# A change to a kernel

A Trainium2 kernel in raw Bass. Each change is traced through the code before it is run; then its result is given, and at the end why.

## The inputs

The reference program's inputs, by name, type and shape:

~~~text
L0_attn_inputs: float32 [32, 256, 128]
L0_attn_Wq: float32 [128, 64]
L0_attn_Wk: float32 [128, 64]
L0_attn_Wg1: float32 [128, 16]
L0_attn_Wg2: float32 [16, 64]
L0_attn_Wv: float32 [128, 128]
L0_attn_Wg: float32 [128, 128]
L0_attn_bg: float32 [128]
L0_attn_Wo: float32 [128, 128]
L0_ffn_router_w: float32 [8, 128]
L0_ffn_w1: float32 [8, 128, 256]
L0_ffn_w2: float32 [8, 256, 128]
~~~

## The kernel

This version passes the check below.

~~~python
from contextlib import ExitStack
import concourse.bass as bass
from concourse import mybir
ALU = mybir.AluOpType
ACT = mybir.ActivationFunctionType
AX_X = mybir.AxisListType.X
F32 = mybir.dt.float32
F16 = mybir.dt.float16
U32 = mybir.dt.uint32
P = 128
TILES = 4
TOK = TILES * P
HEADS, DK, DV = 16, 4, 8
KW = HEADS * DK
SW = HEADS * DK * DV
EXPERTS = 8
FH = 2
GATE_NORM = 16.0
EPS = 1e-5
CQ, CK, CG, CR, CV, CO, CW = 0, 64, 128, 192, 200, 328, 456
def gla_moe_kernel(nc, x, Wq, Wk, Wg1, Wg2, Wv, Wg, bg, Wo, router_w, w1, w2, out):
    blocks = x.shape[0] * x.shape[1] // TOK
    assert blocks % 2 == 0 and blocks >= 8
    xb = x.rearrange("(n s) (c p) d -> n c p s d", s=2, p=P)
    ob = out.rearrange("(n s) (c p) d -> n c p s d", s=2, p=P)
    def pieces(dram, n, tiles):
        return ((dram[n, 0, 0:P - 1], tiles[1:P, 0:TILES:2, :]), (dram[n, 0, P - 1:P], tiles[0:1, 0:TILES:2, :]),
                (dram[n, 1], tiles[:, 1:TILES:2, :]))
    PIECES = 3
    with ExitStack() as ctx:
        def sb(name, shape, dt=F32):
            return ctx.enter_context(nc.sbuf_tensor(name, shape, dt))
        def sem(name):
            return ctx.enter_context(nc.semaphore(name))
        def ps(name):
            return ctx.enter_context(nc.psum_tensor(name, [P, 512], F32))
        h_ps = [ps(f"h_ps{i}") for i in range(4)]
        y_ps = [ps(f"y_ps{i}") for i in range(2)]
        state_ps = ps("state_ps")
        misc_ps = ps("misc_ps")
        wall = sb("wall", [P, CW])
        wall_hi, wall_lo = sb("wall_hi", [P, CW], F16), sb("wall_lo", [P, CW], F16)
        w1_raw, w2_raw = sb("w1_raw", [P, EXPERTS, 256]), sb("w2_raw", [P, EXPERTS, FH, P])
        w1_hi, w1_lo = sb("w1_hi", [P, EXPERTS, 256], F16), sb("w1_lo", [P, EXPERTS, 256], F16)
        w2_hi, w2_lo = sb("w2_hi", [P, EXPERTS, FH, P], F16), sb("w2_lo", [P, EXPERTS, FH, P], F16)
        wo = sb("wo", [P, P])
        wg1_in, wg2_in, router_in = sb("wg1_in", [P, 16]), sb("wg2_in", [16, KW]), sb("router_in", [EXPERTS, P])
        wg1_t = sb("wg1_t", [16, P])
        vmean = sb("vmean", [P, HEADS])
        bg_row, ones_row, bias = sb("bg_row", [1, P]), sb("ones_row", [1, P]), sb("bias", [P, P])
        ident = sb("ident", [P, P])
        tri, first_half, decay_sum = ([sb(f"{n}{i}", [P, P]) for i in range(2)] for n in ("tri", "first_half", "decay_sum"))
        expert_no = sb("expert_no", [P, TILES, EXPERTS])
        minus_half = sb("minus_half", [P, TILES * HEADS])
        x_in = [sb(f"x_in{i}", [P, TILES, P]) for i in range(2)]
        x_res = [sb(f"x_res{i}", [P, TILES, P]) for i in range(2)]
        y_out = [sb(f"y_out{i}", [P, TILES, P]) for i in range(2)]
        acc = [sb(f"acc{i}", [P, TILES, P]) for i in range(2)]
        attn = [sb(f"attn{i}", [P, TOK]) for i in range(2)]
        xt_hi = [sb(f"xt_hi{i}", [P, TOK], F16) for i in range(2)]
        xt_lo = [sb(f"xt_lo{i}", [P, TOK], F16) for i in range(2)]
        proj = [sb(f"proj{i}", [P, TILES, CW]) for i in range(2)]
        q_dec, k_dec, carry_dec = sb("q_dec", [P, TILES, KW]), sb("k_dec", [P, TILES, KW]), sb("carry_dec", [1, 2, KW])
        g_first, carry_half = sb("g_first", [1, 2, KW]), sb("carry_half", [1, 2, KW])
        mix = [sb(f"mix{i}", [P, TILES, EXPERTS]) for i in range(2)]
        stats, moments = sb("stats", [P, TILES, 6]), sb("moments", [P, TILES, 2])
        var_eps, rstd, shift = (sb(n, [P, TILES]) for n in ("var_eps", "rstd", "shift"))
        xn = sb("xn", [P, TILES, P])
        kg_neg, kg_exp, kg_ln, log_g = (sb(n, [P, TILES, KW]) for n in ("kg_neg", "kg_exp", "kg_ln", "log_g"))
        e_pos, e_neg = sb("e_pos", [P, TILES, KW]), sb("e_neg", [P, TILES, KW])
        top, top_no = sb("top", [P, TILES, 8]), sb("top_no", [P, TILES, 8], U32)
        top_nof, gap, gap_t = sb("top_nof", [P, TILES, 8]), sb("gap", [P, TILES]), sb("gap_t", [P, TILES])
        p1, p2 = sb("p1", [P, TILES]), sb("p2", [P, TILES])
        pick1, pick2 = sb("pick1", [P, TILES, EXPERTS]), sb("pick2", [P, TILES, EXPERTS])
        kv = [sb(f"kv{i}", [P, SW]) for i in range(4)]
        carry = [sb(f"carry{i}", [1, SW]) for i in range(2)]
        qs = [sb(f"qs{i}", [P, SW]) for i in range(2)]
        o, o_sq = sb("o", [P, TILES, P]), sb("o_sq", [P, TILES, P])
        o_var, o_r = sb("o_var", [P, TILES * HEADS]), sb("o_r", [P, TILES * HEADS])
        o_ve, o_ln = sb("o_ve", [P, TILES * HEADS]), sb("o_ln", [P, TILES * HEADS])
        gate_in, gate_t, gate = (sb(n, [P, TILES, P]) for n in ("gate_in", "gate_t", "gate"))
        o_n, go = sb("o_n", [P, TILES, P]), sb("go", [P, TILES, P])
        go_t = sb("go_t", [P, TOK])
        sil_t, fin1, fin2 = (sb(n, [P, TOK]) for n in ("sil_t", "fin1", "fin2"))
        h_act = [[sb(f"h_act{i}{f}", [P, TOK]) for f in range(FH)] for i in range(2)]
        h_hi = [[sb(f"h_hi{i}{f}", [P, TOK], F16) for f in range(FH)] for i in range(4)]
        h_lo = [[sb(f"h_lo{i}{f}", [P, TOK], F16) for f in range(FH)] for i in range(4)]
        w_small, w1_loaded, w2_loaded, consts, ones_made = (
            sem("w_small"), sem("w1_loaded"), sem("w2_loaded"), sem("consts"), sem("ones_made"))
        w1_high, w2_high, w1_split, w2_split = sem("w1_high"), sem("w2_high"), sem("w1_split"), sem("w2_split")
        wprep, wprep_pe, split_done = sem("wprep"), sem("wprep_pe"), sem("split_done")
        dve_past = sem("dve_past")
        x_loaded = [sem(f"x_loaded{i}") for i in range(2)]
        res_loaded = [sem(f"res_loaded{i}") for i in range(2)]
        stored = [sem(f"stored{i}") for i in range(2)]
        ln_step, rstd_done, shift_done, xn_done = sem("ln_step"), sem("rstd_done"), sem("shift_done"), sem("xn_done")
        xt_turned, xt_hi_done, xt_lo_done = sem("xt_turned"), sem("xt_hi_done"), sem("xt_lo_done")
        proj_done, proj_copied = sem("proj_done"), sem("proj_copied")
        router_step, gap_done, gap_t_done, mix_done = sem("router_step"), sem("gap_done"), sem("gap_t_done"), sem("mix_done")
        kg_neg_done, kg_exp_done, kg_ln_done, log_g_done = (
            sem("kg_neg_done"), sem("kg_exp_done"), sem("kg_ln_done"), sem("log_g_done"))
        decay_done, e_done, q_done, k_done = sem("decay_done"), sem("e_done"), sem("q_done"), sem("k_done")
        kv_done, state_done, carry_done = sem("kv_done"), sem("state_done"), sem("carry_done")
        kv_joined, decayed = sem("kv_joined"), sem("decayed")
        qs_done, o_done, o_sq_done, o_var_done, o_ve_done, o_ln_done, o_r_done = (
            sem("qs_done"), sem("o_done"), sem("o_sq_done"), sem("o_var_done"), sem("o_ve_done"), sem("o_ln_done"),
            sem("o_r_done"))
        gate_in_done, gate_t_done, gate_done, o_n_done, go_done = (
            sem("gate_in_done"), sem("gate_t_done"), sem("gate_done"), sem("o_n_done"), sem("go_done"))
        go_turned, go_t_done, wo_done, attn_done = sem("go_turned"), sem("go_t_done"), sem("wo_done"), sem("attn_done")
        up_done, gelu_done = sem("up_done"), sem("gelu_done")
        lo_done = [sem(f"lo_done{f}") for f in range(FH)]
        down_done, added = sem("down_done"), sem("added")
        sil_done, fin1_done, fin2_done, out_done = sem("sil_done"), sem("fin1_done"), sem("fin2_done"), sem("out_done")
        PROJ_SLOTS = (0, 1, 4, 5)
        STATE_SLOTS = (0, 2, 3, 4)
        ORDER = (0, 2, 1, 3)
        CONSTS = 6 + EXPERTS + 5 + 3
        def wait(eng, s, value):
            if not isinstance(value, int) or value > 0:
                eng.wait_ge(s, value)
        def proj_bank(n, i):
            return h_ps[i] if isinstance(n, int) and n == 0 else misc_ps
        def phases(eng, phase):
            def run(pair, k, least, most):
                def at(d):
                    i = k + d
                    return (2 * pair + i, pair + i // 2, i % 2) if least <= d <= most else None
                phase(at)
            run(0, -2, 2, 2)
            run(0, -1, 1, 2)
            run(0, 0, 0, 2)
            run(0, 1, -1, 2)
            run(0, 2, -2, 2)
            with eng.Fori(1, blocks // 2 - 2) as pair:
                run(pair, 1, -2, 2)
                run(pair, 2, -2, 2)
            run(0, blocks - 3, -2, 2)
            run(0, blocks - 2, -2, 1)
            run(0, blocks - 1, -2, 0)
            run(0, blocks, -2, -1)
            run(0, blocks + 1, -2, -2)
        block = ctx.enter_context(nc.Block())
        @block.sync
        def _(sp):
            for src, dst in pieces(xb, 0, x_in[0]):
                sp.dma_start(dst, src).then_inc(x_loaded[0], 16)
            for dst, src in ((wall[:, CQ:CQ + KW], Wq), (wall[:, CK:CK + KW], Wk), (wall[:, CV:CV + P], Wv),
                             (wall[:, CO:CO + P], Wg), (wg1_in[:, :], Wg1), (wg2_in[:, :], Wg2),
                             (router_in[:, :], router_w), (wo[:, :], Wo),
                             (bg_row[:, :], bg.rearrange("(a n) -> a n", a=1))):
                sp.dma_start(dst, src).then_inc(w_small, 16)
            sp.dma_start(w1_raw[:, :, :], w1.rearrange("e d f -> d e f")).then_inc(w1_loaded, 16)
            sp.dma_start(w2_raw[:, :, :, :], w2.rearrange("e (h p) d -> p e h d", p=P)).then_inc(w2_loaded, 16)
            def phase(at):
                if at(2) and not (isinstance(at(2)[0], int) and at(2)[0] == 0):
                    n, half, par = at(2)
                    wait(sp, xn_done, n - 1)
                    for src, dst in pieces(xb, n, x_in[par]):
                        sp.dma_start(dst, src).then_inc(x_loaded[par], 16)
                if at(-1):
                    m, mh, mp = at(-1)
                    wait(sp, out_done, m - 1)
                    for src, dst in pieces(xb, m, x_res[mp]):
                        sp.dma_start(dst, src).then_inc(res_loaded[mp], 16)
                if at(-2):
                    b, bh, bp = at(-2)
                    wait(sp, out_done, b + 1)
                    for dst, src in pieces(ob, b, y_out[bp]):
                        sp.dma_start(dst, src).then_inc(stored[bp], 16)
            phases(sp, phase)
            sp.wait_ge(stored[0], 16 * PIECES * (blocks // 2))
            sp.wait_ge(stored[1], 16 * PIECES * (blocks // 2))
        @block.gpsimd
        def _(pool):
            pool.memset(ones_row[:, :], 1.0).then_inc(ones_made, 1)
            made = 0
            for m, v in ((ident, 0.0), (tri[0], 1.0), (tri[1], 1.0), (first_half[0], 1.0), (first_half[1], 1.0),
                         (minus_half, -0.5)):
                pool.memset(m[:, :], v).then_inc(consts, 1)
                made += 1
            for e in range(EXPERTS):
                pool.memset(expert_no[:, :, e:e + 1], float(e)).then_inc(consts, 1)
                made += 1
            pool.wait_ge(consts, made)
            for m, op, base, rows, cols, fill in (
                    (ident, ALU.not_equal, 0, 1, -1, 1.0),
                    (tri[0], ALU.is_ge, 0, -1, 1, 0.0),
                    (tri[1], ALU.is_ge, 0, -1, 1, 0.0),
                    (first_half[0], ALU.is_ge, P // 2, -1, 0, 0.0),
                    (first_half[1], ALU.is_ge, P // 2 - 1, -1, 0, 0.0)):
                pool.affine_select(out=m[:, :], in_=m[:, :], compare_op=op, fill=fill, base=base,
                                   pattern=[[cols, P]], channel_multiplier=rows).then_inc(consts, 1)
                made += 1
            pool.wait_ge(consts, made)
            for rows, v in ((tri[0][0:1, 1:P], 0.0), (tri[0][:, 0:1], 1.0), (first_half[0][0:1, :], 0.0)):
                pool.memset(rows, v).then_inc(consts, 1)
                made += 1
            assert made == CONSTS
            def outer(b, bp, i):
                j = ORDER[i]
                if i == 0:
                    wait(pool, k_done, b + 1)
                    wait(pool, state_done, 4 * b)
                kk = k_dec[:, j, :].rearrange("p (h k a) -> p h k a", h=HEADS, a=1).broadcast_to([P, HEADS, DK, DV])
                vv = proj[bp][:, j, CV:CV + P].rearrange("p (h a v) -> p h a v", h=HEADS, a=1).broadcast_to([P, HEADS, DK, DV])
                pool.tensor_tensor(kv[j][:, :].rearrange("p (h k v) -> p h k v", h=HEADS, k=DK), kk, vv,
                                   ALU.mult).then_inc(kv_done, 1)
            def join(b, s):
                wait(pool, carry_done, 2 * b + s + 1)
                wait(pool, kv_done, 4 * b + 3 + s)
                pool.tensor_tensor(kv[2 * s + 1][0:1, :], kv[2 * s + 1][0:1, :], carry[s][:, :],
                                   ALU.add).then_inc(kv_joined, 1)
            def low(b, e):
                h = h_act[e % 2][1]
                wait(pool, down_done, 8 * b + e - 3)
                wait(pool, gelu_done, 16 * b + 2 * e + 2)
                pool.tensor_tensor(h_lo[e % 4][1][:, :], h[:, :], h_hi[e % 4][1][:, :],
                                   ALU.subtract).then_inc(lo_done[1], 1)
            def phase(at):
                for e in range(EXPERTS):
                    if at(1) and not at(0) and e == 5:
                        pool.wait_ge(w2_high, 1)
                        pool.tensor_tensor(w2_lo[:, :, :, :], w2_raw[:, :, :, :], w2_hi[:, :, :, :],
                                           ALU.subtract).then_inc(w2_split, 1)
                    if at(2) and e == 2:
                        n, half, par = at(2)
                        wait(pool, ln_step, 3 * n + 3)
                        wait(pool, xn_done, n)
                        pool.tensor_tensor(rstd[:, :], var_eps[:, :], minus_half[:, 0:TILES],
                                           ALU.pow).then_inc(rstd_done, 1)
                    if at(0):
                        low(at(0)[0], e)
                    if at(-1) and e < 2:
                        m, mh, mp = at(-1)
                        outer(m, mp, 2 + e)
                    if at(-1) and e in (1, 2):
                        join(m, e - 1)
                    if at(-1) and e == 7:
                        m = at(-1)[0]
                        wait(pool, o_n_done, m + 1)
                        wait(pool, gate_done, m + 1)
                        wait(pool, go_turned, m)
                        pool.tensor_tensor(go[:, :, :], o_n[:, :, :], gate[:, :, :], ALU.mult).then_inc(go_done, 1)
                    if at(-2) and e == 3:
                        m2, _, bp = at(-2)
                        wait(pool, attn_done, m2 + 1)
                        wait(pool, added, 8 * m2 + 8)
                        wait(pool, fin2_done, m2)
                        pool.tensor_tensor(fin1[:, :], acc[bp][:, :, :].rearrange("p t d -> p (t d)"), attn[bp][:, :],
                                           ALU.mult).then_inc(fin1_done, 1)
                    if at(0) and e == 5:
                        b, bh, bp = at(0)
                        wait(pool, gate_done, b)
                        pool.tensor_tensor(gate_in[:, :, :], proj[bp][:, :, CO:CO + P],
                                           bias[:, :].rearrange("p (a n) -> p a n", a=1).broadcast_to([P, TILES, P]),
                                           ALU.add).then_inc(gate_in_done, 1)
                    if at(0) and e == 6:
                        b, bh, bp = at(0)
                        wait(pool, e_done, 3 * b + 3)
                        wait(pool, qs_done, 4 * b)
                        pool.tensor_tensor(k_dec[:, :, :], proj[bp][:, :, CK:CK + KW], e_neg[:, :, :],
                                           ALU.mult).then_inc(k_done, 1)
                        outer(b, bp, 0)
                        pool.tensor_tensor(q_dec[:, :, :], proj[bp][:, :, CQ:CQ + KW], e_pos[:, :, :],
                                           ALU.mult).then_inc(q_done, 1)
                    if at(0) and e == 7:
                        outer(b, bp, 1)
            phases(pool, phase)
        @block.scalar
        def _(act):
            def gelu(b, e):
                for f in range(FH):
                    wait(act, up_done, 16 * b + 2 * e + f + 1)
                    wait(act, down_done, 8 * b + e - 3)
                    wait(act, lo_done[f], 8 * b + e - 1)
                    act.activation(h_hi[e % 4][f][:, :], h_ps[e % 2 * 2 + f][:, :], ACT.Gelu)
                    act.activation(h_act[e % 2][f][:, :], h_ps[e % 2 * 2 + f][:, :], ACT.Gelu).then_inc(gelu_done, 1)
            def exponentials(m, b, n):
                act.preload_act_table_set("natural_log_exp_and_others")
                if m is not None:
                    wait(act, o_ve_done, m + 1)
                    wait(act, o_r_done, m)
                    act.activation(o_ln[:, :], o_ve[:, :], ACT.Ln).then_inc(o_ln_done, 1)
                if n is not None:
                    wait(act, kg_neg_done, n + 1)
                    wait(act, kg_ln_done, n)
                    act.activation(kg_exp[:, :, :], kg_neg[:, :, :], ACT.Exp).then_inc(kg_exp_done, 1)
                if b is not None:
                    wait(act, decay_done, b + 1)
                    wait(act, q_done, b)
                    wait(act, decayed, 2 * b)
                    dec = misc_ps[:, 0:TILES * KW].rearrange("p (t k) -> p t k", t=TILES)
                    act.activation(e_neg[:, :, :], dec, ACT.Exp, scale=-1.0 / GATE_NORM).then_inc(e_done, 1)
                    act.activation(e_pos[:, :, :], dec, ACT.Exp, scale=1.0 / GATE_NORM).then_inc(e_done, 1)
                    act.activation(g_first[:, :, :], log_g[0:1, 1:TILES:2, :], ACT.Exp,
                                   scale=1.0 / GATE_NORM).then_inc(e_done, 1)
                if m is not None:
                    wait(act, o_ln_done, m + 1)
                    wait(act, o_n_done, m)
                    act.activation(o_r[:, :], o_ln[:, :], ACT.Exp, scale=-0.5).then_inc(o_r_done, 1)
                if n is not None:
                    wait(act, kg_exp_done, n + 1)
                    wait(act, log_g_done, n)
                    act.activation(kg_ln[:, :, :], kg_exp[:, :, :], ACT.Ln, bias=1.0).then_inc(kg_ln_done, 1)
            def phase(at):
                for e in range(EXPERTS):
                    if at(1) and not at(0) and e == 0:
                        act.wait_ge(w1_loaded, 16)
                        act.activation(w1_hi[:, :, :], w1_raw[:, :, :], ACT.Copy).then_inc(w1_high, 1)
                    if at(1) and not at(0) and e == 5:
                        act.wait_ge(w2_loaded, 16)
                        act.activation(w2_hi[:, :, :, :], w2_raw[:, :, :, :], ACT.Copy).then_inc(w2_high, 1)
                    if at(2) and e == 4:
                        n, half, par = at(2)
                        wait(act, shift_done, n + 1)
                        wait(act, xt_turned, n)
                        for j in range(TILES):
                            i = act.activation(xn[:, j, :], x_in[par][:, j, :], ACT.Identity, bias=shift[:, j:j + 1],
                                               scale=rstd[:, j:j + 1])
                        i.then_inc(xn_done, 1)
                    if at(-1) and e == 6:
                        m = at(-1)[0]
                        wait(act, o_done, 4 * m + 4)
                        wait(act, o_var_done, m)
                        act.activation(o_sq[:, :, :], o[:, :, :], ACT.Square).then_inc(o_sq_done, 1)
                    if at(2):
                        n, half, par = at(2)
                        if e == 7:
                            wait(act, xt_turned, n + 1)
                            wait(act, up_done, 16 * (n - 1))
                            wait(act, proj_done, 4 * (n - 1))
                            act.activation(xt_hi[par][:, :], misc_ps[:, :], ACT.Copy).then_inc(xt_hi_done, 1)
                    if at(0):
                        b = at(0)[0]
                        gelu(b, e)
                    if at(-2):
                        m2, _, bp = at(-2)
                        if e == 1:
                            wait(act, added, 8 * m2 + 8)
                            wait(act, fin2_done, m2)
                            act.activation(sil_t[:, :], acc[bp][:, :, :].rearrange("p t d -> p (t d)"), ACT.Tanh,
                                           scale=0.5).then_inc(sil_done, 1)
                        if e == 2:
                            wait(act, go_turned, m2 + 1)
                            wait(act, wo_done, m2)
                            act.activation(go_t[:, :], misc_ps[:, :], ACT.Copy).then_inc(go_t_done, 1)
                        if e == 3:
                            wait(act, wo_done, m2 + 1)
                            wait(act, fin1_done, m2 - 1)
                            act.activation(attn[bp][:, :], misc_ps[:, :], ACT.Copy).then_inc(attn_done, 1)
                    if at(-1):
                        m, _, mp = at(-1)
                        if e == 0:
                            wait(act, gate_in_done, m + 1)
                            wait(act, gate_done, m)
                            act.activation(gate_t[:, :, :], gate_in[:, :, :], ACT.Tanh, scale=0.5).then_inc(gate_t_done, 1)
                    if at(1):
                        n, half, par = at(1)
                        if e in PROJ_SLOTS:
                            i = PROJ_SLOTS.index(e)
                            wait(act, proj_done, 4 * n + i + 1)
                            wait(act, kv_done, 4 * (n - 2) + i + 1)
                            if i == 0:
                                wait(act, gate_in_done, n - 1)
                                wait(act, mix_done, n - 1)
                                wait(act, q_done, n - 1)
                                wait(act, log_g_done, n - 1)
                            act.activation(proj[par][:, ORDER[i], :], proj_bank(n, i)[:, 0:CW], ACT.Copy).then_inc(proj_copied, 1)
                        if e == 7:
                            wait(act, gap_done, n + 1)
                            wait(act, router_step, 5 * n - 1)
                            act.activation(gap_t[:, :], gap[:, :], ACT.Tanh, scale=0.5).then_inc(gap_t_done, 1)
                    if e == 6:
                        exponentials(*(at(d)[0] if at(d) else None for d in (-1, 0, 1)))
            phases(act, phase)
        @block.vector
        def _(dve):
            def split_small():
                dve.wait_ge(w_small, 16 * 9)
                dve.tensor_reduce(vmean[:, :], wall[:, CV:CV + P].rearrange("p (h v) -> p h v", v=DV), AX_X,
                                  ALU.add).then_inc(wprep, 1)
                dve.tensor_scalar(wall[:, CK:CK + KW], wall[:, CK:CK + KW], DK ** -0.5, None, ALU.mult).then_inc(wprep, 1)
                dve.wait_ge(wprep_pe, 1)
                dve.tensor_copy(wg1_t[:, :], misc_ps[0:16, 0:P]).then_inc(wprep, 1)
                dve.tensor_copy(wall[:, CR:CR + EXPERTS], misc_ps[:, P:P + EXPERTS]).then_inc(wprep, 1)
                dve.tensor_copy(bias[:, :], misc_ps[:, 2 * P:3 * P]).then_inc(wprep, 1)
                dve.wait_ge(wprep, 5)
                vv = wall[:, CV:CV + P].rearrange("p (h v) -> p h v", v=DV)
                dve.scalar_tensor_tensor(out=vv, in0=vmean[:, :].rearrange("p (h a) -> p h a", a=1).broadcast_to([P, HEADS, DV]),
                                         scalar=-1.0 / DV, in1=vv, op0=ALU.mult, op1=ALU.add).then_inc(wprep, 1)
                dve.wait_ge(wprep_pe, 2)
                dve.tensor_copy(wall[:, CG:CG + KW], misc_ps[:, 3 * P:3 * P + KW]).then_inc(wprep, 1)
                dve.wait_ge(consts, CONSTS)
                for i in range(2):
                    dve.tensor_tensor(decay_sum[i][:, :], tri[i][:, :], first_half[i][:, :], ALU.subtract).then_inc(wprep, 1)
                dve.wait_ge(wprep, 9)
                dve.tensor_copy(wall_hi[:, :], wall[:, :]).then_inc(wprep, 1)
                dve.wait_ge(wprep, 10)
                dve.tensor_tensor(wall_lo[:, :], wall[:, :], wall_hi[:, :], ALU.subtract).then_inc(split_done, 1)
            def layer_norm(n, half, par):
                wait(dve, x_loaded[par], 16 * PIECES * (half + 1))
                wait(dve, ln_step, 3 * n - 1)
                wait(dve, xn_done, n)
                wait(dve, rstd_done, n)
                for j in range(TILES):
                    i = dve.bn_stats(stats[:, j, :], x_in[par][:, j, :])
                i.then_inc(ln_step, 1)
                wait(dve, ln_step, 3 * n + 1)
                dve.sem_inc(dve_past, 1)
                for j in range(TILES):
                    i = dve.bn_aggr(moments[:, j, :], stats[:, j, :])
                i.then_inc(ln_step, 1)
                wait(dve, ln_step, 3 * n + 2)
                dve.tensor_scalar(var_eps[:, :], moments[:, :, 1], EPS, None, ALU.add).then_inc(ln_step, 1)
            def mean_shift(n):
                wait(dve, rstd_done, n + 1)
                wait(dve, xn_done, n)
                dve.scalar_tensor_tensor(out=shift[:, :], in0=moments[:, :, 0], scalar=-1.0, in1=rstd[:, :],
                                         op0=ALU.mult, op1=ALU.mult).then_inc(shift_done, 1)
            def x_low(n, par):
                wait(dve, xt_hi_done, n + 1)
                dve.tensor_tensor(xt_lo[par][:, :], misc_ps[:, :], xt_hi[par][:, :], ALU.subtract).then_inc(xt_lo_done, 1)
            def negative_abs(n, par):
                wait(dve, proj_copied, 4 * n + 4)
                wait(dve, kg_exp_done, n)
                kg = proj[par][:, :, CG:CG + KW]
                dve.scalar_tensor_tensor(out=kg_neg[:, :, :], in0=kg, scalar=-1.0, in1=kg, op0=ALU.mult,
                                         op1=ALU.min).then_inc(kg_neg_done, 1)
            def router(n, par):
                wait(dve, mix_done, n)
                wait(dve, gap_t_done, n)
                dve.sem_inc(dve_past, 1)
                for j in range(TILES):
                    i = dve.max(top[:, j, :], proj[par][:, j, CR:CR + EXPERTS])
                i.then_inc(router_step, 1)
                wait(dve, router_step, 5 * n + 1)
                dve.tensor_tensor(gap[:, :], top[:, :, 1], top[:, :, 0], ALU.subtract).then_inc(gap_done, 1)
                for j in range(TILES):
                    i = dve.max_index(top_no[:, j, :], top[:, j, :], proj[par][:, j, CR:CR + EXPERTS])
                i.then_inc(router_step, 1)
                wait(dve, router_step, 5 * n + 2)
                dve.tensor_copy(top_nof[:, :, :], top_no[:, :, :]).then_inc(router_step, 1)
                wait(dve, router_step, 5 * n + 3)
                for k, pick in enumerate((pick1, pick2)):
                    i = dve.tensor_tensor(pick[:, :, :], expert_no[:, :, :],
                                          top_nof[:, :, k:k + 1].broadcast_to([P, TILES, EXPERTS]), ALU.is_equal)
            def mix_weights(n, par):
                wait(dve, gap_t_done, n + 1)
                dve.tensor_scalar(p1[:, :], gap_t[:, :], -0.5, 0.5, ALU.mult, ALU.add)
                dve.tensor_scalar(p2[:, :], gap_t[:, :], 0.5, 0.5, ALU.mult, ALU.add).then_inc(router_step, 1)
                wait(dve, router_step, 5 * n + 4)
                for pick, pk in ((pick1, p1), (pick2, p2)):
                    i = dve.tensor_tensor(pick[:, :, :], pick[:, :, :],
                                          pk[:, :].rearrange("p (t a) -> p t a", a=1).broadcast_to([P, TILES, EXPERTS]), ALU.mult)
                i.then_inc(router_step, 1)
                wait(dve, router_step, 5 * n + 5)
                wait(dve, added, 8 * (n - 1))
                dve.tensor_tensor(mix[par][:, :, :], pick1[:, :, :], pick2[:, :, :], ALU.add).then_inc(mix_done, 1)
            def log_gate(n, par):
                wait(dve, kg_ln_done, n + 1)
                wait(dve, e_done, 3 * n)
                dve.scalar_tensor_tensor(out=log_g[:, :, :], in0=proj[par][:, :, CG:CG + KW], scalar=0.0,
                                         in1=kg_ln[:, :, :], op0=ALU.min, op1=ALU.subtract).then_inc(log_g_done, 1)
            def carry_decay(b):
                wait(dve, e_done, 3 * b + 3)
                wait(dve, carry_done, 2 * b)
                dve.tensor_tensor(carry_half[:, :, :], e_pos[0:1, 0:TILES:2, :], e_neg[0:1, 1:TILES:2, :],
                                  ALU.mult).then_inc(decayed, 1)
                wait(dve, decayed, 2 * b + 1)
                dve.tensor_tensor(carry_dec[:, :, :], carry_half[:, :, :], g_first[:, :, :],
                                  ALU.mult).then_inc(decayed, 1)
            def carry_on(b, bp, s):
                wait(dve, state_done, 4 * b + s + 1)
                wait(dve, decayed, 2 * b + 2)
                wait(dve, kv_joined, 2 * (b - 1) + s + 1)
                dd = carry_dec[0:1, s, :].rearrange("p (h k a) -> p h k a", h=HEADS, a=1).broadcast_to([1, HEADS, DK, DV])
                dve.tensor_tensor(carry[s][:, :].rearrange("p (h k v) -> p h k v", h=HEADS, k=DK),
                                  state_ps[0:1, :].rearrange("p (h k v) -> p h k v", h=HEADS, k=DK), dd,
                                  ALU.mult).then_inc(carry_done, 1)
            def read_state(b, bp, i):
                j = ORDER[i]
                wait(dve, o_done, 4 * b + i - 1)
                wait(dve, state_done, 4 * b + i + 1)
                wait(dve, q_done, b + 1)
                qq = q_dec[:, j, :].rearrange("p (h k a) -> p h k a", h=HEADS, a=1).broadcast_to([P, HEADS, DK, DV])
                dve.tensor_tensor(qs[i % 2][:, :].rearrange("p (h k v) -> p h k v", h=HEADS, k=DK),
                                  state_ps[:, :].rearrange("p (h k v) -> p h k v", h=HEADS, k=DK), qq,
                                  ALU.mult).then_inc(qs_done, 1)
            def sum_keys(b, bp, i):
                j = ORDER[i]
                wait(dve, qs_done, 4 * b + i + 1)
                if i == 0:
                    wait(dve, o_n_done, b)
                dve.tensor_reduce(o[:, j, :].rearrange("p (h v) -> p h v", h=HEADS),
                                  qs[i % 2][:, :].rearrange("p (h k v) -> p h v k", h=HEADS, k=DK), AX_X,
                                  ALU.add).then_inc(o_done, 1)
            def head_var(b):
                wait(dve, o_sq_done, b + 1)
                wait(dve, o_ln_done, b)
                dve.tensor_reduce(o_var[:, :], o_sq[:, :, :].rearrange("p t (h v) -> p (t h) v", v=DV), AX_X,
                                  ALU.add).then_inc(o_var_done, 1)
                wait(dve, o_var_done, b + 1)
                dve.tensor_scalar(o_ve[:, :], o_var[:, :], 4.0 / DV, 4.0 * EPS, ALU.mult,
                                  ALU.add).then_inc(o_ve_done, 1)
            def gate_silu(b):
                wait(dve, gate_t_done, b + 1)
                wait(dve, go_done, b)
                dve.scalar_tensor_tensor(out=gate[:, :, :], in0=gate_t[:, :, :], scalar=1.0, in1=gate_in[:, :, :],
                                         op0=ALU.add, op1=ALU.mult).then_inc(gate_done, 1)
            def gated(b):
                wait(dve, o_r_done, b + 1)
                wait(dve, go_done, b)
                dve.tensor_tensor(o_n[:, :, :].rearrange("p t (h v) -> p (t h) v", v=DV),
                                  o[:, :, :].rearrange("p t (h v) -> p (t h) v", v=DV),
                                  o_r[:, :].rearrange("p (h a) -> p h a", a=1).broadcast_to([P, TILES * HEADS, DV]),
                                  ALU.mult).then_inc(o_n_done, 1)
            def low(b, e):
                wait(dve, down_done, 8 * b + e - 3)
                wait(dve, gelu_done, 16 * b + 2 * e + 1)
                dve.tensor_tensor(h_lo[e % 4][0][:, :], h_act[e % 2][0][:, :], h_hi[e % 4][0][:, :],
                                  ALU.subtract).then_inc(lo_done[0], 1)
            def add_expert(b, bp, e):
                wait(dve, down_done, 8 * b + e + 1)
                if e == 0:
                    wait(dve, mix_done, b + 1)
                    wait(dve, fin1_done, b - 1)
                else:
                    wait(dve, added, 8 * b + e)
                for j in range(TILES):
                    y, w = y_ps[e % 2][:, j * P:(j + 1) * P], mix[bp][:, j, e:e + 1]
                    if e == 0:
                        i = dve.tensor_scalar(acc[bp][:, j, :], y, w, None, ALU.mult)
                    else:
                        i = dve.scalar_tensor_tensor(out=acc[bp][:, j, :], in0=y, scalar=w, in1=acc[bp][:, j, :],
                                                     op0=ALU.mult, op1=ALU.add)
                i.then_inc(added, 1)
            def finish(b, bh, bp):
                wait(dve, fin1_done, b + 1)
                wait(dve, sil_done, b + 1)
                wait(dve, out_done, b)
                dve.scalar_tensor_tensor(out=fin2[:, :], in0=sil_t[:, :], scalar=1.0, in1=fin1[:, :], op0=ALU.add,
                                         op1=ALU.mult).then_inc(fin2_done, 1)
                wait(dve, fin2_done, b + 1)
                wait(dve, res_loaded[bp], 16 * PIECES * (bh + 1))
                wait(dve, stored[bp], 16 * PIECES * bh)
                dve.scalar_tensor_tensor(out=y_out[bp][:, :, :].rearrange("p t d -> p (t d)"), in0=fin2[:, :],
                                         scalar=0.5, in1=x_res[bp][:, :, :].rearrange("p t d -> p (t d)"),
                                         op0=ALU.mult, op1=ALU.add).then_inc(out_done, 1)
            def phase(at):
                for e in range(EXPERTS):
                    if at(1) and e == 6:
                        negative_abs(at(1)[0], at(1)[2])
                    if at(-1) and e == 6:
                        head_var(at(-1)[0])
                    if at(0) and e >= 4:
                        add_expert(at(0)[0], at(0)[2], e - 4)
                    if at(-1) and e < 4:
                        add_expert(at(-1)[0], at(-1)[2], EXPERTS - 4 + e)
                    if at(0) and e == 7:
                        carry_decay(at(0)[0])
                    if at(2) and e == 7:
                        x_low(at(2)[0], at(2)[2])
                    if at(-1) and e in STATE_SLOTS and e > 0:
                        m, mh, mp = at(-1)
                        i = STATE_SLOTS.index(e)
                        if i < 2:
                            carry_on(m, mp, i)
                        read_state(m, mp, i)
                    if at(0):
                        low(at(0)[0], e)
                    if at(-1) and e == 0:
                        carry_on(at(-1)[0], at(-1)[2], 0)
                        read_state(at(-1)[0], at(-1)[2], 0)
                    if at(0) and e == 1:
                        log_gate(at(0)[0], at(0)[2])
                        mix_weights(at(0)[0], at(0)[2])
                    if at(2) and e == 1:
                        layer_norm(*at(2))
                    if at(2) and e == 3:
                        mean_shift(at(2)[0])
                    if e == 4 and not at(1) and at(2):
                        split_small()
                    if at(-2) and e == 4:
                        finish(*at(-2))
                    if at(-1):
                        m, mh, mp = at(-1)
                        if e in STATE_SLOTS:
                            sum_keys(m, mp, STATE_SLOTS.index(e))
                        if e == 5:
                            gate_silu(m)
                        if e == 7:
                            gated(m)
                    if at(1):
                        n, half, par = at(1)
                        if e == 6:
                            router(n, par)
                        if e == 4 and not at(0):
                            dve.wait_ge(w1_high, 1)
                            dve.tensor_tensor(w1_lo[:, :, :], w1_raw[:, :, :], w1_hi[:, :, :],
                                              ALU.subtract).then_inc(w1_split, 1)
            phases(dve, phase)
        @block.tensor
        def _(pe):
            pe.wait_ge(consts, CONSTS)
            pe.wait_ge(ones_made, 1)
            pe.wait_ge(w_small, 16 * 9)
            pe.transpose(misc_ps[0:16, 0:P], wg1_in[:, :], ident[:, :])
            pe.transpose(misc_ps[:, P:P + EXPERTS], router_in[:, :], ident[0:EXPERTS, 0:EXPERTS])
            pe.matmul(misc_ps[:, 2 * P:3 * P], ones_row[:, :], bg_row[:, :], start=True, stop=True).then_inc(wprep_pe, 1)
            pe.wait_ge(wprep, 5)
            pe.matmul(misc_ps[:, 3 * P:3 * P + KW], wg1_t[:, :], wg2_in[:, :], start=True, stop=True).then_inc(wprep_pe, 1)
            pe.wait_ge(split_done, 1)
            def three(dst, a_hi, a_lo, b_hi, b_lo, start=True, stop=True):
                pe.matmul(dst, a_hi, b_hi, start=start, stop=False)
                pe.matmul(dst, a_hi, b_lo, start=False, stop=False)
                return pe.matmul(dst, a_lo, b_hi, start=False, stop=stop)
            def up(b, bp, e):
                if e == 0:
                    wait(pe, xt_lo_done, b + 1)
                    if isinstance(b, int) and b == 0:
                        pe.wait_ge(w1_split, 1)
                        pe.wait_ge(proj_copied, 4)
                for f in range(FH):
                    wait(pe, gelu_done, 16 * b + 2 * e + f - 3)
                    c = slice(f * P, (f + 1) * P)
                    three(h_ps[e % 2 * 2 + f][:, :], w1_hi[:, e, c], w1_lo[:, e, c], xt_hi[bp][:, :],
                          xt_lo[bp][:, :]).then_inc(up_done, 1)
            def down(b, e):
                if isinstance(b, int) and b == 0 and e == 0:
                    pe.wait_ge(w2_split, 1)
                wait(pe, lo_done[0], 8 * b + e + 1)
                wait(pe, lo_done[1], 8 * b + e + 1)
                wait(pe, added, 8 * b + e - 1)
                for j in range(TILES):
                    c = slice(j * P, (j + 1) * P)
                    for f in range(FH):
                        i = three(y_ps[e % 2][:, c], h_hi[e % 4][f][:, c], h_lo[e % 4][f][:, c], w2_hi[:, e, f, :],
                                  w2_lo[:, e, f, :], start=(f == 0), stop=(f == FH - 1))
                i.then_inc(down_done, 1)
            def project(n, par, i):
                j = ORDER[i]
                if i == 0:
                    wait(pe, xt_lo_done, n + 1)
                elif proj_bank(n, i) is misc_ps:
                    wait(pe, proj_copied, 4 * n + i)
                if i == 2:
                    wait(pe, attn_done, n - 2)
                c = slice(j * P, (j + 1) * P)
                three(proj_bank(n, i)[:, 0:CW], xt_hi[par][:, c], xt_lo[par][:, c], wall_hi[:, :],
                      wall_lo[:, :]).then_inc(proj_done, 1)
            def states(b, i):
                wait(pe, kv_done, 4 * b + i + 1)
                wait(pe, qs_done, 4 * b + i)
                if i < 2:
                    pe.matmul(state_ps[:, :], tri[0][:, :], kv[ORDER[i]][:, :], start=True, stop=True).then_inc(state_done, 1)
                else:
                    if i == 2:
                        wait(pe, carry_done, 2 * b + 2)
                    wait(pe, kv_joined, 2 * b + i - 1)
                    pe.matmul(state_ps[:, :], tri[1][:, :], kv[ORDER[i]][:, :], start=True, stop=True).then_inc(state_done, 1)
            def decay(b, last):
                wait(pe, log_g_done, b + 1)
                if last:
                    wait(pe, attn_done, b - 1)
                else:
                    wait(pe, proj_copied, 4 * b + 8)
                for c in range(2):
                    dst = misc_ps[:, 0:TILES * KW].rearrange("p (t k) -> p t k", k=KW)[:, c:TILES:2, :]
                    i = pe.matmul(dst, decay_sum[c][:, :], log_g[:, c:TILES:2, :], start=True, stop=True)
                i.then_inc(decay_done, 1)
            def phase(at):
                for e in range(EXPERTS):
                    if at(0):
                        b = at(0)[0]
                        up(b, at(0)[2], e)
                    if at(0) and e >= 3:
                        down(b, e - 3)
                    if at(-1) and e < 3:
                        down(at(-1)[0], EXPERTS - 3 + e)
                    if at(-1) and e in STATE_SLOTS:
                        states(at(-1)[0], STATE_SLOTS.index(e))
                    if at(0) and e == 6:
                        decay(b, not at(1))
                    if at(2) and e == 7:
                        n, half, par = at(2)
                        wait(pe, xn_done, n + 1)
                        wait(pe, e_done, 3 * (n - 1))
                        if isinstance(n, int) and n == 1:
                            wait(pe, proj_copied, 4)
                        for j in range(TILES):
                            i = pe.transpose(misc_ps[:, j * P:(j + 1) * P], xn[:, j, :], ident[:, :])
                        i.then_inc(xt_turned, 1)
                    if at(-2):
                        m2 = at(-2)[0]
                        if e == 2:
                            wait(pe, go_done, m2 + 1)
                            if at(1):
                                wait(pe, proj_copied, 4 * m2 + 14)
                            elif at(-1):
                                wait(pe, e_done, 3 * (m2 + 2))
                            else:
                                wait(pe, attn_done, m2)
                            for j in range(TILES):
                                i = pe.transpose(misc_ps[:, j * P:(j + 1) * P], go[:, j, :], ident[:, :])
                            i.then_inc(go_turned, 1)
                        if e == 3:
                            wait(pe, go_t_done, m2 + 1)
                            for j in range(TILES):
                                c = slice(j * P, (j + 1) * P)
                                i = pe.matmul(misc_ps[:, c], go_t[:, c], wo[:, :], start=True, stop=True)
                            i.then_inc(wo_done, 1)
                    if at(1) and e in PROJ_SLOTS:
                        project(at(1)[0], at(1)[2], PROJ_SLOTS.index(e))
            phases(pe, phase)
_INS = ['L0_attn_inputs', 'L0_attn_Wq', 'L0_attn_Wk', 'L0_attn_Wg1', 'L0_attn_Wg2', 'L0_attn_Wv', 'L0_attn_Wg',
        'L0_attn_bg', 'L0_attn_Wo', 'L0_ffn_router_w', 'L0_ffn_w1', 'L0_ffn_w2']
_OUTS = [((32, 256, 128), 'float32')]
def kernel(**inputs):
    import numpy as _np
    import concourse.bacc as _bacc
    from concourse import mybir as _mybir
    from concourse.bass_utils import run_bass_kernel_spmd as _run
    nc = _bacc.Bacc("TRN2", target_bir_lowering=False, num_devices=1)
    arrays, args = {}, []
    for name in _INS:
        a = _np.ascontiguousarray(inputs[name])
        arrays[f"in_{name}_dram"] = a
        args.append(nc.dram_tensor(f"in_{name}_dram", a.shape, _mybir.dt.from_np(a.dtype), kind="ExternalInput").ap())
    for i, (shape, dtype) in enumerate(_OUTS):
        dt = _mybir.dt.from_np(_np.dtype(dtype))
        args.append(nc.dram_tensor(f"out_{i}_dram", shape, dt, kind="ExternalOutput").ap())
    gla_moe_kernel(nc, *args)
    r = _run(nc, [arrays], core_ids=[0])
    got = tuple(r.results[0][f"out_{i}_dram"] for i in range(len(_OUTS)))
    return got[0]
~~~

## The check

Each version is built for the chip and then run in the instruction-level simulator with its race detector on. The run must end, and the outputs must be finite and agree with the reference within bounds. A version can fail by a data race, a semaphore race, a deadlock, NaN or inf, wrong values, a read of memory that it has not written, or a refusal by the build. The simulator fills memory that was never written with NaN and refuses most reads of bytes that still belong to an earlier tile.

## Change 1, to the kernel above

~~~diff
--- before.py
+++ after.py
@@ -112,7 +112,7 @@
         lo_done = [sem(f"lo_done{f}") for f in range(FH)]
         down_done, added = sem("down_done"), sem("added")
         sil_done, fin1_done, fin2_done, out_done = sem("sil_done"), sem("fin1_done"), sem("fin2_done"), sem("out_done")
-        PROJ_SLOTS = (0, 1, 4, 5)
+        PROJ_SLOTS = (0, 4, 5, 6)
         STATE_SLOTS = (0, 2, 3, 4)
         ORDER = (0, 2, 1, 3)
         CONSTS = 6 + EXPERTS + 5 + 3
@@ -371,7 +371,7 @@
                             wait(act, gap_done, n + 1)
                             wait(act, router_step, 5 * n - 1)
                             act.activation(gap_t[:, :], gap[:, :], ACT.Tanh, scale=0.5).then_inc(gap_t_done, 1)
-                    if e == 6:
+                    if e == 6 and (at(-1) or at(1)):
                         exponentials(*(at(d)[0] if at(d) else None for d in (-1, 0, 1)))
             phases(act, phase)
         @block.vector
@@ -610,7 +610,7 @@
             pe.matmul(misc_ps[:, 2 * P:3 * P], ones_row[:, :], bg_row[:, :], start=True, stop=True).then_inc(wprep_pe, 1)
             pe.wait_ge(wprep, 5)
             pe.matmul(misc_ps[:, 3 * P:3 * P + KW], wg1_t[:, :], wg2_in[:, :], start=True, stop=True).then_inc(wprep_pe, 1)
-            pe.wait_ge(split_done, 1)
+            pe.wait_ge(wprep, 7)
             def three(dst, a_hi, a_lo, b_hi, b_lo, start=True, stop=True):
                 pe.matmul(dst, a_hi, b_hi, start=start, stop=False)
                 pe.matmul(dst, a_hi, b_lo, start=False, stop=False)
@@ -640,6 +640,8 @@
                 i.then_inc(down_done, 1)
             def project(n, par, i):
                 j = ORDER[i]
+                if isinstance(n, int) and n == 0:
+                    pe.wait_ge(split_done, 1)
                 if i == 0:
                     wait(pe, xt_lo_done, n + 1)
                 elif proj_bank(n, i) is misc_ps:
~~~

### Trace

1. The hunks.
- Hunk 1: `PROJ_SLOTS` goes from (0, 1, 4, 5) to (0, 4, 5, 6). It moves PE `project` and the ACT copy into `proj`, and touches `misc_ps`, `proj_done`, `proj_copied`, plus every wait on `proj_copied`.
- Hunk 2: `exponentials` at e == 6 is called only if `at(-1) or at(1)`.
- Hunk 3: the PE prologue waits on `wprep >= 7` in place of `split_done >= 1`.
- Hunk 4: `project` for block 0 waits on `split_done >= 1`.

2. Hunk 2. The phases run with (least, most) = (2,2), (1,2), (0,2), (-1,2), (-2,2) repeated, (-2,1), (-2,0), (-2,-1), (-2,-2). The call is dropped only in (2,2) and (-2,-2), where m, b and n are all None and only the table preload was issued. Phase (0,2) has `at(1)` and phase (-2,0) has `at(-1)`, so every block's decay exponentials remain. No increment is lost.

3. Hunks 3 and 4, data. The first PE work after the prologue is the transposes of `xn` into `misc_ps` at e == 7 of phase (2,2). The last prologue read of `misc_ps` is the DVE copy of `misc_ps[:, 3 * P:3 * P + KW]`, the seventh `wprep` increment, so 7 is the right count on the in-order DVE queue. The first PE reader of `wall_hi` and `wall_lo` is `project(0, ...)`, which hunk 4 guards. `decay_sum` is read by `decay(0)`, later on PE than that wait, and `split_done` follows `wait_ge(wprep, 9)`. The data is covered.

4. Hunk 3, semaphore. Can different increments meet `wprep >= 7`? All increments come from DVE in queue order. The sixth and seventh have no `wprep` wait between them, and the eighth and ninth follow with only a `consts` wait. A complaint about the semaphore is possible here but is not shown by the lines.

5. Hunk 1, slot 6 on PE. In one slot the PE order is `up`, `down`, `states`, `decay(b, not at(1))` at e == 6, and finally `project` for `e in PROJ_SLOTS`. With the change, `project(n, par, 3)` sits at e == 6, after `decay`. In a phase with `at(0)` = b and `at(1)` = n = b + 1, `decay` executes:
`wait(pe, proj_copied, 4 * b + 8)`.
Does that count arrive before PE passes this wait?

6. Counting `proj_copied`. ACT increments once per copy, four per block. 4b + 8 = 4(b + 1) + 4 means all four copies of block b + 1. In the passing code the fourth projection was at e == 5, before `decay`, which agrees with the constant.

7. First phases by hand.
- Phase (1,2): `at(0)` is None, so there is no `decay`. PE projects block 0 at e = 0, 4, 5, 6 into `h_ps[0..3]`. ACT copies at e = 0, 4, 5, 6, and the e == 6 copy precedes `exponentials`. DVE `negative_abs(0)` waits on `proj_copied >= 4`, which is met; `kg_neg_done` = 1 then frees `exponentials`. The phase ends with `proj_copied` = 4.
- Phase (0,2): b = 0, n = 1. Projections i = 0, 1, 2 at e = 0, 4, 5 bring `proj_done` to 7 and `proj_copied` to at most 7.
- At e == 6 PE enters `decay(0, False)` and waits on `proj_copied >= 8`.

8. Who gives the eighth increment? The ACT copy at e == 6, i = 3, after `wait(act, proj_done, 4 * n + i + 1)`, that is `proj_done >= 8`. The eighth `proj_done` comes from `project(1, par, 3)`, which PE issues after `decay(0)` in its own stream. PE blocks on ACT, ACT blocks on PE, and no other line increments either semaphore. The cycle holds on every schedule, in the third phase. Middle trips and phase (-2,1) carry the same cycle but are never reached.

9. Does anything fail earlier? The moved projections for block 1 write `misc_ps`. For i = 0, `xt_lo_done >= 2` follows a wait in program order: `x_low(1)` is the last reader of block 1's transposes, and it waits on `xt_hi_done`. For i = 1 and 2, `proj_copied >= 4 * n + i` (5, 6) orders each write after the previous copy. Phase (0,2) has no `at(-2)`, so no `go` or `wo` use of `misc_ps` intervenes. In phase (1,2) the transposes of block 1 keep `wait(pe, proj_copied, 4)`. These accesses stay ordered.

10. Later places, unreached. `wait(pe, proj_copied, 4 * m2 + 14)` at e == 2, with n = m2 + 3, asks for 4n + 2, two copies of block n. The second projection is now at e == 4, after that wait on PE, which is a second cycle in phase (-2,2). No new buffer, operand or space is introduced.

11. Weighing. The cycle of steps 7 and 8 is certain and is met in phase (0,2) at e == 6. The `wprep >= 7` wait comes earlier but gives only a possible semaphore complaint, and its data is ordered. The forecast is a hang, with PE stuck on `proj_copied >= 8` and ACT on `proj_done >= 8`.

Verdict before the run: it deadlocks (chance of passing: 2 in 100).

### Result

The version deadlocked.

~~~text
DeadlockException: Deadlock detected!
simulate(): machine quiescent with 36 timeline(s) still parked — deadlock:
  core 0 I-2252: parked on SemWait { wait: SyncWait { sync_type: semaphore, id: 127, ant_name: Some("proj_copied"), wait_mode: sem_ge_imm, wait_value: Some(8), wait_reg: None }, receive_overhead_ns: 11 }
  core 0 I-294: parked on SemWait { wait: SyncWait { sync_type: semaphore, id: 137, ant_name: Some("e_done"), wait_mode: sem_ge_imm, wait_value: Some(3), wait_reg: None }, receive_overhead_ns: 35 }
  core 0 I-4031: parked on SemWait { wait: SyncWait { sync_type: semaphore, id: 127, ant_name: Some("proj_copied"), wait_mode: sem_ge_imm, wait_value: Some(8), wait_reg: None }, receive_overhead_ns: 29 }
[cut]
~~~

## Trying a fix

Steps 7 and 8 found it: `proj_copied` at 8 parks `decay(0)` and `negative_abs(1)`, and `e_done` at 3 waits behind them. `decay` must follow the fourth projection. Step 10's wait needs `4 * m2 + 13`, and the `attn_done` guard belongs on projection 1.

~~~diff
--- before.py
+++ after.py
@@ -647,5 +647,5 @@
                 elif proj_bank(n, i) is misc_ps:
                     wait(pe, proj_copied, 4 * n + i)
-                if i == 2:
+                if i == 1:
                     wait(pe, attn_done, n - 2)
                 c = slice(j * P, (j + 1) * P)
@@ -683,6 +683,4 @@
                     if at(-1) and e in STATE_SLOTS:
                         states(at(-1)[0], STATE_SLOTS.index(e))
-                    if at(0) and e == 6:
-                        decay(b, not at(1))
                     if at(2) and e == 7:
                         n, half, par = at(2)
@@ -699,5 +697,5 @@
                             wait(pe, go_done, m2 + 1)
                             if at(1):
-                                wait(pe, proj_copied, 4 * m2 + 14)
+                                wait(pe, proj_copied, 4 * m2 + 13)
                             elif at(-1):
                                 wait(pe, e_done, 3 * (m2 + 2))
@@ -715,4 +713,6 @@
                     if at(1) and e in PROJ_SLOTS:
                         project(at(1)[0], at(1)[2], PROJ_SLOTS.index(e))
+                    if at(0) and e == 6:
+                        decay(b, not at(1))
             phases(pe, phase)
 _INS = ['L0_attn_inputs', 'L0_attn_Wq', 'L0_attn_Wk', 'L0_attn_Wg1', 'L0_attn_Wg2', 'L0_attn_Wv', 'L0_attn_Wg',
~~~

The fourth projection now precedes `decay`, and ACT copies it before `exponentials`, so the cycle opens. At slot 2 only one copy of block n exists, which 4 * m2 + 13 counts. Projection 1 then waits for the `attn` copy before it overwrites `misc_ps`; projections 2 and 3 follow it. The remaining risk is a semaphore complaint about `wprep >= 7`, yet its increments are ordered on the DVE queue, so a pass is likely. Chance of passing: 88 in 100.

The patched version passed the check.

The run confirms that the version ends with correct values and no race; it was not run on a chip. The patch cures the cycle and keeps all four hunks. Moving `decay` takes no overlap away: `decay` writes `misc_ps`, and its wait on `4 * b + 8` already held it behind the fourth copy. The new count of 13 and the moved `attn_done` guard were not tested alone. Giving the message's waits to `decay(0)` and `negative_abs(1)` is likely, since the message names no engines.

## Why change 1 failed

The rule comes from the code: an engine cannot pass a wait whose increment depends on an instruction later in its own stream. Before the change the last projection stood in slot 5, ahead of `decay` in slot 6, so the same wait could be met.

A chip would hang too (not run): the cycle holds on every schedule, and the Trainium skill's "Debugging Trainium Hangs" lists unsatisfiable semaphore waits as a cause of hangs.

The trace in hindsight. Steps 5 to 8 decided it, and they hold.

ACT's wait on `proj_done >= 8` is not among the printed lines, so it rests on the code. The trace did not list DVE's `negative_abs(1)` as a second waiter on 8.

Step 3 took DVE completion order from queue order. Step 4's doubt is settled for the simulator only: the patched version keeps `pe.wait_ge(wprep, 7)`.

Step 10's second cycle recounts correctly (m2 = 0 needs 14, and 13 are reachable) but was not run. The patched version lowers that wait to 13.

Steps 9 and 10 did not name a further effect of the new slots. The guard `wait(pe, attn_done, n - 2)` stood at i == 2, while projection 1 now writes `misc_ps` in slot 4, after the `wo` matmuls of slot 3 and with no wait for the copy into `attn`. The hang came before any phase where this matters, so no run showed it.

To carry over. When a slot table moves a producer later in a hand-scheduled phase, list every wait on the counts it feeds, including counts relayed through another engine. Check that no wait whose count needs the moved increment stands earlier in the producer's own stream, the order inside one slot included; a wait that earlier increments can meet may stay there. Then check that each guard tied to an index still stands no later than the first instruction that overwrites the buffer after its other use.
